# A change to a kernel

A Trainium2 kernel in raw Bass. Each change is traced through the code before it is run; then its result is given, and at the end why.

## The inputs

The reference program's inputs, by name, type and shape:

~~~text
x: float32 [4, 256, 64, 64]
L0_conv_qkv_w: float32 [768, 256, 1, 1]
L0_conv_qkv_g: float32 [768]
L0_conv_qkv_b: float32 [768]
L0_conv_qkv_m: float32 [768]
L0_conv_qkv_v: float32 [768]
L0_conv_proj_w: float32 [256, 256, 1, 1]
L0_conv_proj_g: float32 [256]
L0_conv_proj_b: float32 [256]
L0_conv_proj_m: float32 [256]
L0_conv_proj_v: float32 [256]
L0_conv_pe_w: float32 [256, 1, 7, 7]
L0_conv_pe_g: float32 [256]
L0_conv_pe_b: float32 [256]
L0_conv_pe_m: float32 [256]
L0_conv_pe_v: float32 [256]
L1_conv_w_off: float32 [27, 256, 3, 3]
L1_conv_b_off: float32 [27]
L1_conv_w_dcn: float32 [256, 256, 3, 3]
L1_conv_b_dcn: float32 [256]
~~~

## The kernel

This version passes the check below. Parts that the changes do not touch are left out, as marked.

~~~python
import numpy as np
import concourse.bass as bass
from concourse import mybir
from contextlib import ExitStack
F32 = mybir.dt.float32
F16 = mybir.dt.float16
I32 = mybir.dt.int32
ALU = mybir.AluOpType
ACT = mybir.ActivationFunctionType
AX = mybir.AxisListType
B, C, H, W = 4, 256, 64, 64
P = 128
KC = C // P
AREA = 4
NA = B * AREA
AN = H * W // AREA
HEADS, HD = 8, C // 8
HG, HQ = 2, 4
NT = AN // P
CH = AN // 512
GN_EPS, BN_EPS = 1e-5, 1e-5
SCALE = float(HD) ** -0.5
KS7 = 7
MS = 32.0
PAIRS = H // 2
TAPS = 9
GH, GW = H + 3, W + 4
REC = 2 * C
TE = 5
# ... lines 30 to 36 stand in the diff
        self.eng, self.sem, self.base, self.n = eng, sem, base, 0
    def did(self, ins):
        ins.then_inc(self.sem, 1)
        self.n += 1
        return self.n
    def wait(self, n=None):
        self.eng.wait_ge(self.sem, self.base + (self.n if n is None else n))
    def step(self, ins):
        self.did(ins)
        self.wait()
def build(nc, xa, consts, bn, vbn, wq, wv, wp, toe, woff, boff, basep, wd, bd, out):
    top = ExitStack()
    with top:
        def sb(ctx, name, shape, dt=F32):
            return ctx.enter_context(nc.sbuf_tensor(name, shape, dt))
        def pb(ctx, name, shape, dt=F32):
            return ctx.enter_context(nc.psum_tensor(name, shape, dt))
        def sem(name):
            return top.enter_context(nc.semaphore(name))
        s_gate = sem("s_pool_gate")
        ya_d = nc.dram_tensor("attn_out", (NA, P, KC, AN), F32).ap()
        v_d = nc.dram_tensor("v_pixel_major", (NA, P, NT, C), F32).ap()
        x1_d = nc.dram_tensor("x_after_layer0", (NA, P, KC, AN), F32).ap()
        rec_d = nc.dram_tensor("reciprocals", (HQ, AN), F32).ap()
        tab = nc.dram_tensor("gather_table", (B * GH * GW, REC), F32).ap()
# ... lines 62 to 66 left out
        gn = sb(top, "gn", [P, NA, 4])
        agg = sb(top, "agg", [P, B, KC, 2])
        mom = sb(top, "mom", [P, B, KC, 2])
        grp = sb(top, "grp", [P, B, KC, 2])
        rst = sb(top, "rst", [P, B, KC])
        tmp = sb(top, "tmp", [P, B, KC])
        epst = sb(top, "epst", [P, 1])
        def groupnorm_table(dve, ch, s_mom, s_avg, s_var, s_std, psum):
            ch.step(dve.tensor_tensor(tmp[:, :, :], agg[:, :, :, 0], agg[:, :, :, 0], ALU.mult))
            ch.step(dve.tensor_tensor(mom[:, :, :, 1], agg[:, :, :, 1], tmp[:, :, :], ALU.add))
# ... lines 77 to 85 left out
            for b in range(B):
                for k in range(KC):
                    dst = gn[:, b * AREA:(b + 1) * AREA, :]
                    ch.did(dve.tensor_copy(dst[:, :, 2 * k:2 * k + 1],
                                           tmp[:, b, k:k + 1].unsqueeze(1).broadcast_to([P, AREA, 1])))
                    ch.did(dve.tensor_copy(dst[:, :, 2 * k + 1:2 * k + 2],
                                           grp[:, b, k, 1:2].unsqueeze(1).broadcast_to([P, AREA, 1])))
            ch.wait()
        with ExitStack() as st:
            xs = sb(st, "xs", [P, 2, KC, AN])
            bst = sb(st, "bst", [P, AREA, KC, CH, 6])
            pst = pb(st, "pst", [P, B * KC * 2])
# ... lines 98 to 104 left out
            with nc.Block() as block:
                @block.sync
                def _(sp):
                    sp.dma_start(cst[:, :, :], consts).then_inc(s_cst, 16)
                    sp.dma_start(bns[:, :, :], bn).then_inc(s_cst, 16)
                    with sp.Fori(0, NA // 2) as i:
                        for h in range(2):
                            sp.wait_ge(s_used, i * 2 + h + 1)
                            sp.dma_start(xs[:, h, :, :], xa[bass.ds(i * 2 + h, 1)].rearrange(
                                "a p k n -> p (a k) n")).then_inc(s_x[h], 16)
                @block.vector
                def _(dve):
# ... lines 117 to 120 left out
                    dve.sem_inc(s_used, 2)
                    dve.wait_ge(s_cst, 32)
                    dve.tensor_scalar(bns[:, 3, :], bns[:, 3, :], BN_EPS, None, ALU.add).then_inc(s_bv, 1)
# ... lines 124 to 133 left out
                    with dve.Fori(0, B) as b:
                        lp = Chain(dve, s_ch, b * STEPS + first)
                        for a in range(AREA):
# ... lines 137 to 141 left out
                            dve.sem_inc(s_used, 1)
# ... lines 143 to 163 left out
        with ExitStack() as st:
# ... lines 165 to 201 left out
            s_mm = sem("s_max_scores")
# ... lines 203 to 207 left out
            s_fin, s_yo = sem("s_acc_copied"), sem("s_yo")
# ... lines 209 to 243 left out
            with nc.Block() as block:
                @block.sync
                def _(sp):
                    sp.dma_start(wqk[:, :, :, :], wq).then_inc(s_w, 16)
                    sp.dma_start(wvs[:, :, :], wv).then_inc(s_w, 16)
                    sp.dma_start(vrow[:, :, :], vbn.unsqueeze(0).broadcast_to([P, 4, C])).then_inc(s_w, 16)
                    def load_x(j):
                        src = xa[j:j + 1] if isinstance(j, int) else xa[bass.ds(j, 1)]
                        sp.dma_start(xin[:, :, :], src.rearrange("a p k n -> p (a k) n")).then_inc(s_xin, 16)
                    def stack(j, odd, g):
                        sp.wait_ge(s_hl, j * 4 + (2 * g + 2))
                        for h in range(HQ):
                            rows = slice(HD * h, HD * h + HD)
# ... lines 257 to 260 left out
                    def max_rows(j, odd, g):
                        sp.wait_ge(s_ms, j * (2 * HG) + (2 * g + 2))
                        for r, src in ((96, mhi), (97, mlo)):
                            sp.dma_start(qs2[r:r + 1, odd, g, :, :].rearrange("o h n -> o (h n)"),
                                         src[:, g, :]).then_inc(s_mrow[g], 16)
                    def store(dst, j, src, done):
                        to = dst[j:j + 1] if isinstance(j, int) else dst[bass.ds(j, 1)]
                        sp.dma_start(to.rearrange("a p t c -> p (a t) c"), src).then_inc(done, 16)
# ... lines 269 to 306 left out
                    sp.wait_ge(s_yo, NA * HG * CH)
                    store(ya_d, NA - 1, yo_all, s_out)
                    sp.wait_ge(s_out, 16 * NA)
                    sp.wait_ge(s_vout, 16 * NA)
                @block.gpsimd
                def _(gp):
                    gp.memset(ones[:, :], 1.0).then_inc(s_ready, 1)
                    def normalise(j):
                        src = gn[:, j:j + 1, :] if isinstance(j, int) else gn[:, bass.ds(j, 1), :]
                        gp.tensor_copy(cur[:, :], src.rearrange("p a s -> p (a s)")).then_inc(s_cur, 1)
                        gp.wait_ge(s_cur, j + 1)
                        gp.wait_ge(s_xin, j * 16 + 16)
                        gp.sem_inc(s_gate, 1)
                        for k in range(KC):
                            gp.tensor_scalar(xn[:, k, :], xin[:, k, :], cur[:, 2 * k:2 * k + 1],
                                             cur[:, 2 * k + 1:2 * k + 2], ALU.mult, ALU.add).then_inc(s_pn, 1)
                        gp.wait_ge(s_pn, j * KC + KC)
                        gp.sem_inc(s_xn, 1)
                    def add(i, g, m, h):
# ... lines 326 to 330 left out
                        gp.sem_inc(s_gate, 1)
                        gp.tensor_tensor(psum[:, g, h, :], pr[:, 0, h, :] if m == 1 else psum[:, g, h, :],
                                         pr[:, m % 2, h, :], ALU.add).then_inc(s_pa, 1)
                    def body(i, odd, first, last):
                        for g in range(HG):
                            for m in range(1, NT):
                                for h in range(HP):
                                    add(i, g, m, h)
                                if m == 1 and g == 0 and not last:
                                    gp.wait_ge(s_v, i * NT + NT)
                                    gp.sem_inc(s_gate, 1)
# ... lines 342 to 345 left out
                def _(act):
                    act.sem_inc(s_e, E0)
# ... lines 348 to 360 left out
                    def copy_num(i, g):
                        act.wait_ge(s_pv, i * (HG * NT) + ((g + 1) * NT + 1))
                        act.wait_ge(s_yo, i * (HG * CH) + g * CH)
                        for c in range(CH):
                            act.copy(num[:, c, :], acc[:, c, :]).then_inc(s_fin, 1)
# ... lines 366 to 402 left out
                def _(dve):
# ... lines 404 to 406 left out
                    dve.tensor_scalar(vrow[:, 3, :], vrow[:, 3, :], BN_EPS, None, ALU.add).then_inc(s_vs, 1)
# ... lines 408 to 415 left out
                    dve.sem_inc(s_ready, 1)
# ... lines 417 to 424 left out
                    def max_chunk(j, g, n):
                        dve.wait_ge(s_mm, mcount(j, g, n + 1))
# ... lines 427 to 440 left out
                    def add(i, g, m):
# ... lines 442 to 447 left out
                        dve.tensor_tensor(psum[:, g, h, :], pr[:, 0, h, :] if m == 1 else psum[:, g, h, :],
                                          pr[:, m % 2, h, :], ALU.add).then_inc(s_da, 1)
# ... lines 450 to 452 left out
                    def divide(i, g):
                        dve.wait_ge(s_fin, i * (HG * CH) + (g + 1) * CH)
# ... lines 455 to 500 left out
                def _(pe):
                    pe.wait_ge(s_ready, 2)
                    pe.sem_inc(s_pv, 1)
                    pe.sem_inc(s_den, 1)
# ... lines 505 to 532 left out
                    def max_unit(j, odd, g, n):
# ... lines 534 to 538 left out
                        pe.matmul(mring[n % 2][:, :], qs2[0:96, odd, g, h, t * P:(t + 1) * P],
                                  ks2[0:96, odd, g, h, c * 512:(c + 1) * 512], start=True, stop=True).then_inc(s_mm, 1)
# ... lines 541 to 556 left out
                    def weigh(i, g, m, c):
# ... lines 558 to 561 left out
                        if m == 0 and (g or not isinstance(i, int) or i):
                            pe.wait_ge(s_fin, i * (HG * CH) + (g * CH + c + 1 - CH))
# ... lines 564 to 569 left out
                    def denominators(i, g, last):
                        pe.wait_ge(s_pa, i * (HG * ADDS * HP) + (g + 1) * ADDS * HP)
                        pe.wait_ge(s_da, i * (HG * ADDS) + (g + 1) * ADDS)
                        for c in range(CH):
                            if g == 0 and c:
                                pe.wait_ge(s_tt, i * HG + 2)
                            elif last:
                                pe.wait_ge(s_dn, i * (HG * CH) + g * CH)
                            elif g:
# ... lines 579 to 586 left out
                    def body(i, odd, first, last):
                        for g in range(HG):
                            before = (i, 0) if g else (i - 1, 1)
                            for slot in range(SLOTS):
# ... lines 591 to 605 left out
                                if h % 2:
                                    if m:
                                        weigh(i, g, m - 1, h // 2)
                                    elif not (first and g == 0):
# ... lines 610 to 618 left out
                        max_unit(0, 0, 0, n)
                    max_transpose(0, 0, False)
                    over_areas(pe, body)
                    for c in range(CH):
                        weigh(NA - 1, 1, NT - 1, c)
                    denominators(NA - 1, 1, True)
        keep = ExitStack()
        top.enter_context(keep)
        va = sb(keep, "va", [P, B, PAIRS, C])
        with ExitStack() as st:
            tb = [sb(st, f"toep{n}", [P, TCH, TE, P]) for n in range(2)]
            vc = sb(st, "vc", [P, 2, TCH, B, PAIRS])
            s_vc = sem("s_vc")
            pc = [pb(st, f"pc{n}", [P, 4, B, PAIRS]) for n in range(4)]
            s_va, s_t = [sem("s_va0"), sem("s_va1")], [sem("s_t0"), sem("s_t1")]
# ... lines 634 to 648 stand in the diff
                            for r in range(2):
                                row = i * (2 * TCH * TE) + (r * C + n * TCH) * TE
# ... lines 651 to 660 stand in the diff
                    with pe.Fori(0, TURNS) as i:
                        for q in range(QUADS):
                            if q % (QUADS // 2) == 0:
                                pe.wait_ge(s_t[q // (QUADS // 2)], i * 32 + 32)
                                pe.wait_ge(s_vc, i * 2 + q // (QUADS // 2) + 1)
                            pe.wait_ge(s_te, i * QUADS + q + 1)
                            for c4 in range(4):
                                c = q * 4 + c4
                                for n, j in enumerate((0, -1, 1, -2, 2)):
                                    lo, hi = max(0, -j), PAIRS - max(0, j)
                                    mm = pe.matmul(
                                        pc[q][:, c4, :, lo:hi],
                                        tb[c // TCH][:, c % TCH, 2 - j, :],
                                        vc[:, c // TCH, c % TCH, :, lo + j:hi + j],
                                        start=n == 0, stop=n == 4, skip_group_check=True)
# ... lines 676 to 681 stand in the diff
                        with gp.Fori(half * TURNS // 2, (half + 1) * TURNS // 2) as i:
                            for n in range(2):
                                gp.wait_ge(s_tp, i * QUADS + (n + 1) * QUADS // 2)
                                gp.sem_inc(s_gate, 1)
                                gp.tensor_copy(vc[:, n, :, :, :].rearrange("p c b q -> p (b q) c"),
                                               va[:, :, :, bass.ds(i * (2 * TCH) + n * TCH, TCH)].rearrange(
                                                   "p b q c -> p (b q) c")).then_inc(s_vc, 1)
                def evac(eng, copy, odd):
                    with eng.Fori(0, TURNS) as i:
                        for q in range(odd, QUADS, 2):
                            eng.wait_ge(s_tp, i * QUADS + QUADS + q + 1)
                            eng.wait_ge(s_te, i * QUADS + q + 4)
                            copy(va[:, :, :, bass.ds(i * (2 * TCH) + q * 4, 4)].rearrange("p b q c -> p (b q) c"),
                                 pc[q][:, :, :, :].rearrange("p c b q -> p (b q) c")).then_inc(s_te, 1)
                @block.vector
                def _(dve):
                    dve.sem_inc(s_te, 4)
# ... lines 699 to 702 left out
        with ExitStack() as st:
            wpj = sb(st, "wpj", [P, KC, KC, P])
            pin = sb(st, "pin", [P, NT, C])
            ya = sb(st, "ya", [P, 2, KC, AN])
            xr = sb(st, "xr", [P, 2, KC, AN])
# ... lines 708 to 710 left out
            allst = sb(st, "allst", [P, NA, KC * CH * 6])
# ... lines 712 to 714 left out
            s_ya, s_xr = [sem("s_ya4a"), sem("s_ya4b")], [sem("s_xr4a"), sem("s_xr4b")]
            s_x1o = [sem("s_x1out_a"), sem("s_x1out_b")]
            s_pin, s_tr, s_pes, s_y = sem("s_pin"), sem("s_tr"), sem("s_pes"), sem("s_y4")
# ... lines 718 to 721 left out
            with nc.Block() as block:
                @block.sync
                def _(sp):
                    sp.dma_start(wpj[:, :, :, :], wp).then_inc(s_w, 16)
                    def area(ap, j):
                        return (ap[j:j + 1] if isinstance(j, int) else ap[bass.ds(j, 1)]).rearrange("a p k n -> p (a k) n")
                    def step(i, odd, more):
# ... lines 729 to 732 left out
                        sp.dma_start(area(x1_d, i), xr[:, odd, :, :]).then_inc(s_x1o[odd], 16)
                        if more:
                            sp.wait_ge(s_x1o[odd], i * 8 + (16 - 8 * odd))
                            sp.wait_ge(s_st, i * NTL + NTL)
                            sp.dma_start(xr[:, odd, :, :], area(xa, i + 2)).then_inc(s_xr[odd], 16)
                    for odd in range(2):
                        sp.dma_start(ya[:, odd, :, :], area(ya_d, odd)).then_inc(s_ya[odd], 16)
                        sp.dma_start(xr[:, odd, :, :], area(xa, odd)).then_inc(s_xr[odd], 16)
                    step(0, 0, True)
                    with sp.Fori(1, NA - 4, 2) as i:
                        step(i, 1, True)
                        step(i + 1, 0, True)
                    step(NA - 3, 1, True)
                    for i in (NA - 2, NA - 1):
                        step(i, i % 2, False)
                    for odd in range(2):
                        sp.wait_ge(s_x1o[odd], 16 * NA // 2)
                @block.gpsimd
                def _(gp):
                    vtile = va[:, :, :, :].rearrange("p b q c -> p (b q) c")
                    with gp.Fori(0, NA) as i:
                        gp.wait_ge(s_tr, i * NTL)
                        gp.sem_inc(s_gate, 1)
                        gp.tensor_copy(pin[:, :, :], vtile[:, bass.ds(i * NT, NT), :]).then_inc(s_pin, 1)
                @block.tensor
                def _(pe):
                    pe.wait_ge(s_w, 16)
                    def turn(j):
                        pe.wait_ge(s_pin, j + 1)
                        for n in range(NTL):
                            k, c = n // CH, n % CH
                            if not isinstance(j, int) or j:
                                pe.wait_ge(s_pes, j * NTL + (n + 1 - NTL))
                            for t in range(4):
                                mm = pe.transpose(ptr[n][:, t * P:(t + 1) * P],
                                                  pin[:, c * 4 + t, k * P:(k + 1) * P], flip)
                            mm.then_inc(s_tr, 1)
# ... lines 770 to 781 left out
                    turn(0)
                    over_areas(pe, step)
                    pe.wait_ge(s_mom, 1)
                    pe.matmul(ptr[0][:, 0:B * KC * 2], gavg, mom[:, :, :, :].rearrange("p b k s -> p (b k s)"),
                              start=True, stop=True).then_inc(s_avg, 1)
                @block.scalar
                def _(act):
                    def conv(j, odd):
                        for n in range(NTL):
                            k, c = n // CH, n % CH
                            act.wait_ge(s_tr, j * NTL + (n + 1))
                            if n == 0 and (not isinstance(j, int) or j > 1):
# ... lines 794 to 813 left out
                def _(dve):
                    def add_attention(j, odd):
                        dve.wait_ge(s_ya[odd], j * 8 + (16 - 8 * odd))
                        for n in range(NTL):
                            k, c = n // CH, n % CH
                            sl = slice(c * 512, (c + 1) * 512)
                            dve.wait_ge(s_pes, j * NTL + (n + 1))
                            dve.tensor_tensor(pes[:, odd, k, sl], pes[:, odd, k, sl], ya[:, odd, k, sl], ALU.add
                                              ).then_inc(s_y, 1)
                    def step(i, odd, first, last):
                        if not last:
                            add_attention(i + 1, 1 - odd)
                        dve.wait_ge(s_xr[odd], i * 8 + (16 - 8 * odd))
                        for n in range(NTL):
                            c, o = n // KC, n % KC
                            sl = slice(c * 512, (c + 1) * 512)
                            dve.wait_ge(s_pje, i * NTL + (n + 1))
                            dve.tensor_tensor(xr[:, odd, o, sl], pj[:, o, sl], xr[:, odd, o, sl], ALU.add
                                              ).then_inc(s_x1, 1)
                        for n in range(NTL):
# ... lines 834 to 837 left out
                            dve.bn_stats(bst[:, o, c, :], xr[:, odd, o, c * 512:(c + 1) * 512]).then_inc(s_st, 1)
                        dve.wait_ge(s_st, i * NTL + NTL)
                        row = allst[:, i:i + 1, :] if isinstance(i, int) else allst[:, bass.ds(i, 1), :]
                        dve.tensor_copy(row.rearrange("p a s -> p (a s)"),
                                        bst[:, :, :, :].rearrange("p k c s -> p (k c s)")).then_inc(s_ch, 1)
                    add_attention(0, 0)
                    over_areas(dve, step)
                    dve.wait_ge(s_ch, NA)
                    ch = Chain(dve, s_ch, NA)
                    for b in range(B):
                        for k in range(KC):
                            half = allst[:, b * AREA:(b + 1) * AREA, k * CH * 6:(k + 1) * CH * 6]
                            ch.did(dve.bn_aggr(agg[:, b, k, :], half.rearrange("p a (c s) -> p a c s", s=6)))
                    ch.wait()
                    groupnorm_table(dve, ch, s_mom, s_avg, s_var, s_std, ptr[0][:, 0:B * KC * 2])
        keep.close()
        idx = sb(top, "idx", [P, GROUPS + 1, UNITS], I32)
        wts = sb(top, "wts", [P, GROUPS + 1, UNITS, 4])
        with ExitStack() as st:
            NTB = H * W // P
# ... lines 858 to 864 stand in the diff
            xq = sb(st, "xq", [P, KC, AN])
            xp = sb(st, "xp", [P, 2, KC, H + 2, W + 2])
            s_xq, s_cv = sem("s_xq"), sem("s_curv5")
            pix = sb(st, "pix", [P, 2, NT, C])
            om = sb(st, "om", [P, 2, 512])
            omp = sb(st, "omp", [P, 2, 4, 4, 32])
            off = sb(st, "off", [P, 2, NTB, TAPS])
            pos = sb(st, "pos", [P, 2, NTB, TAPS])
            pint = sb(st, "pint", [P, 2, NTB, TAPS], I32)
            low = sb(st, "low", [P, 2, NTB, TAPS])
            fr = sb(st, "fr", [P, 2, NTB, TAPS])
            inv = sb(st, "inv", [P, 2, NTB, TAPS])
            msk = sb(st, "msk", [P, NTB, TAPS])
            lin = sb(st, "lin", [P, NTB, TAPS])
            ib = sb(st, "ib", [P, UNITS * 8], I32)
            wb = sb(st, "wb", [P, NTB // 4, UNITS, 4])
# ... lines 881 to 893 stand in the diff
                def _(sp):
                    sp.dma_start(wo[:, :, :, :], woff).then_inc(s_c, 16)
                    sp.dma_start(bo[:, :], boff).then_inc(s_c, 16)
# ... lines 897 to 911 stand in the diff
                            for r in range(2):
                                for up in range(2):
                                    first = ((16 * a + r + 1 + up) * GW + 2) * REC + (0 if up else C)
                                    dst = bass.AP(tab.tensor, b * (GH * GW * REC) + first,
                                                  [[REC, W], [2 * GW * REC, NT], [1, C]])
                                    sp.dma_start(dst, pix[W * r:W * r + W, a % 2, :, :]).then_inc(s_tab[a % 2], 16)
                            if last and a >= AREA - 2:
                                continue
                            sp.wait_ge(s_xp, b * (AREA * KC) + (a + 1) * KC)
                            sp.wait_ge(s_xq, b * (AREA * KC) + (a + 1) * KC)
                            j = b * AREA + (a + 2)
                            src = x1_d[j:j + 1] if last else x1_d[bass.ds(j, 1)]
                            sp.dma_start(xin[:, a % 2, :, :], src.rearrange("a p k n -> p (a k) n")
                                         ).then_inc(s_xin[a % 2], 16)
                    with sp.Fori(0, B - 1) as b:
                        areas(b, False)
# ... lines 928 to 937 stand in the diff
                        gp.memset(xp[:, :, :, 1:H + 1, x:x + 1].rearrange("p b k y x -> p (b k) y x"), 0.0).then_inc(s_z, 1)
                    gp.memset(idx[:, GROUPS:GROUPS + 1, :], 0).then_inc(s_z, 1)
                    gp.memset(wts[:, GROUPS:GROUPS + 1, :, :], 0.0).then_inc(s_z, 1)
                    gp.wait_ge(s_z, ZEROED)
                    with gp.Fori(0, B) as b:
                        gp.tensor_copy(cur[:, :], gn[:, bass.ds(b * AREA, 1), :].rearrange("p a s -> p (a s)")
                                       ).then_inc(s_cur, 1)
                        gp.wait_ge(s_cur, b + 1)
                        gp.sem_inc(s_gate, 1)
                        for a in range(AREA):
                            gp.wait_ge(s_xin[a % 2], b * 32 + (a // 2 + 1) * 16)
                            gp.wait_ge(s_pt, (b * AREA + a) * (NT // 2))
                            gp.sem_inc(s_gate, 1)
                            for k in range(KC):
                                gp.tensor_scalar(xq[:, k, :], xin[:, a % 2, k, :], cur[:, 2 * k:2 * k + 1],
                                                 cur[:, 2 * k + 1:2 * k + 2], ALU.mult, ALU.add).then_inc(s_xq, 1)
                        gp.wait_ge(s_xq, (b + 1) * (AREA * KC))
                        gp.sem_inc(s_gate, 1)
                @block.tensor
                def _(pe):
                    pe.wait_ge(s_c, 48)
                    pe.wait_ge(s_z, ZEROED)
                    def turn(b, a):
                        pe.wait_ge(s_xq, b * AK + (a + 1) * KC)
                        for h in range(NT // 2):
                            if a or not isinstance(b, int) or b:
                                pe.wait_ge(s_px, b * (AREA * NT // 2) + ((a - 1) * (NT // 2) + h + 1))
                            for t in range(2):
                                for k in range(KC):
                                    mm = pe.transpose(pt[h][:, t, k * P:(k + 1) * P],
                                                      xq[:, k, (2 * h + t) * P:(2 * h + t + 1) * P], ident)
                            mm.then_inc(s_pt, 1)
                    def step(i, odd, first, last):
                        pe.wait_ge(s_xp, i * AK + AK)
                        for a in range(AREA):
                            if not last:
                                turn(i + 1, a)
# ... lines 975 to 977 left out
                            for tap in range(TAPS):
                                ky, kx = tap // 3, tap % 3
                                for j in range(4):
                                    y0 = 8 * (4 * g + j) + ky
                                    mm = pe.matmul(po[g][32 * j:32 * j + 32, :], wo[:, k, tap, :],
                                                   xp[:, odd, k, y0:y0 + 8, kx:kx + W],
                                                   start=k == 0 and tap == 0, stop=k == KC - 1 and tap == TAPS - 1,
# ... lines 985 to 994 left out
                    for a in range(AREA):
                        turn(0, a)
                    over_areas(pe, step, B)
                @block.scalar
                def _(act):
                    act.wait_ge(s_c, 48)
                    def area(b, odd, a):
                        if a == 0:
                            later = not isinstance(b, int) or b > 0
                            if later:
                                act.wait_ge(s_xp, b * AK)
                            act.copy(curv[:, odd, :], (gn[:, bass.ds(b * AREA, 1), :] if later else gn[:, 0:1, :]
                                                       ).rearrange("p a s -> p (a s)")).then_inc(s_cv, 1)
                            act.wait_ge(s_cv, b + 1)
                            if not isinstance(b, int) or b > 1:
                                act.wait_ge(s_om, b * 2 - 2)
                        act.wait_ge(s_xin[a % 2], b * 32 + (a // 2 + 1) * 16)
                        for k in range(KC):
                            act.activation(xp[:, odd, k, 1 + 16 * a:17 + 16 * a, 1:1 + W],
                                           xin[:, a % 2, k, :].rearrange("p (y x) -> p y x", x=W), ACT.Identity,
                                           bias=curv[:, odd, 2 * k + 1:2 * k + 2],
                                           scale=curv[:, odd, 2 * k:2 * k + 1]).then_inc(s_xp, 1)
                        if a >= 2 or not isinstance(b, int) or b:
                            act.wait_ge(s_tab[a % 2], b * 128 + a // 2 * 64)
                        for h in range(NT // 2):
                            act.wait_ge(s_pt, b * (AREA * NT // 2) + (a * (NT // 2) + h + 1))
# ... lines 1021 to 1035 left out
                    for a in range(AREA):
                        area(0, 0, a)
                    over_areas(act, step, B)
                    masks(B - 1)
                @block.vector
                def _(dve):
                    dve.wait_ge(s_c, 48)
                    dve.wait_ge(s_z, ZEROED)
                    STEPS = 21
                    with dve.Fori(0, B) as b:
# ... lines 1046 to 1052 left out
                        ch.did(dve.tensor_copy(off[:, 0, :, :], flat[:, :, 0:2 * TAPS:2]))
                        ch.did(dve.tensor_copy(off[:, 1, :, :], flat[:, :, 1:2 * TAPS:2]))
                        ch.did(dve.tensor_copy(msk[:, :, :], flat[:, :, 2 * TAPS:3 * TAPS]))
                        ch.wait()
                        dve.sem_inc(s_mi, 1)
                        whole = lambda x: x[:, :, :, :].rearrange("p a t k -> p (a t k)")
                        ch.step(dve.tensor_tensor(whole(pos), whole(off), whole(bpos), ALU.add))
# ... lines 1060 to 1065 left out
                        ch.step(dve.tensor_scalar(whole(inv), whole(fr), -1.0, 1.0, ALU.mult, ALU.add))
                        ch.step(dve.scalar_tensor_tensor(lin[:, :, :], low[:, 0, :, :], float(GW), low[:, 1, :, :],
                                                         ALU.mult, ALU.add))
                        dve.wait_ge(s_mk, b + 1)
                        ch.step(dve.tensor_scalar(
                            ib[:, :].rearrange("p (g k t) -> p g t k", g=8, t=4),
                            lin[:, :, :].rearrange("p (g t) k -> p g t k", t=4),
                            float(2 * GW + 2), None, ALU.add))
# ... lines 1074 to 1081 left out
                        ch.did(dve.tensor_copy(idx[:, bass.ds(b * 8, 8), :].rearrange("p g u -> p (g u)"), ib[:, :]))
                        ch.did(dve.tensor_copy(
                            wts[:, bass.ds(b * 8, 8), :, :].rearrange("p g u n -> p (g u n)"),
# ... lines 1085 to 1088 left out
            with nc.Block() as block:
                @block.vector
                def _(dve):
                    for b in range(1, B):
                        part = idx[:, b * 8:(b + 1) * 8, :].rearrange("p g u -> p (g u)")
                        dve.tensor_scalar(part, part, float(b * GH * GW), None, ALU.add).then_inc(s_ib, 1)
                    dve.wait_ge(s_ib, B - 1)
        with ExitStack() as st:
            wds = sb(st, "wds", [P, KC, TAPS, C])
            bds = sb(st, "bds", [P, KC])
            idc = sb(st, "idc", [P, 2, UNITS], I32)
            wtc = sb(st, "wtc", [P, 2, UNITS, 4])
            gat = sb(st, "gat", [P, RING, 4, C])
            NP = 4
            pa = sb(st, "pa", [P, NP, C])
            pb1 = sb(st, "pbb1", [P, NP, C])
            pb2 = sb(st, "pb2", [P, NP, C])
            sm = sb(st, "sm", [P, NP, C])
            smt = sb(st, "smt", [P, 3, KC, 512])
            xr = sb(st, "xr6", [P, KC, 512])
            ob = sb(st, "ob", [P, 2, KC, 512])
            ptr = [pb(st, f"ptr6_{n}", [P, 2, KC, P]) for n in range(3)]
            pac = [[pb(st, f"pac{n}_{o}", [P, 512]) for o in range(KC)] for n in range(2)]
            s_w, s_ids, s_idr = sem("s_wd"), sem("s_ids"), sem("s_ids_ready")
            s_g = [sem(f"s_gather{r}") for r in range(RING)]
            s_p0, s_c, s_sm = sem("s_p0"), sem("s_corner"), sem("s_sampled")
            s_tr, s_te, s_mm, s_fin = sem("s_tr6"), sem("s_tr6_evac"), sem("s_mm6"), sem("s_fin6")
# ... lines 1116 to 1121 stand in the diff
                    sp.dma_start(wds[:, :, :, :], wd).then_inc(s_w, 16)
                    sp.dma_start(bds[:, :], bd).then_inc(s_w, 16)
                    with sp.Fori(0, IT) as i:
                        for e in range(2):
                            sp.wait_ge(s_fin, (i * 2 + e + 2) * KC)
                            sp.dma_start(xr[:, :, :], x1_d[bass.ds(i, 1), :, :, e * 512:(e + 1) * 512].rearrange(
                                "a p k n -> p (a k) n")).then_inc(s_xr, 16)
                            sp.wait_ge(s_fin, (i * 2 + e + 3) * KC)
                            sp.dma_start(out[bass.ds(i, 1), :, :, e * 512:(e + 1) * 512].rearrange(
                                "a p k n -> p (a k) n"), ob[:, e, :, :]).then_inc(s_o[e], 16)
                    for e in range(2):
                        sp.wait_ge(s_o[e], 16 * IT)
                @block.gpsimd
                def _(gp):
                    with gp.Fori(0, IT) as i:
                        for e in range(2):
                            gp.wait_ge(s_idr, i * 2 + e + 1)
                            gp.sem_inc(s_gate, 1)
                            for u in range(UNITS):
                                n = e * UNITS + u
                                gp.wait_ge(s_sm, i * (2 * UNITS) + n + 1)
                                gp.sem_inc(s_gate, 1)
                                r = u % RING
                                gp.indirect_dma_start(
                                    gat[:, r, :, :].rearrange("p q c -> p (q c)"), None, tab,
                                    bass.IndirectOffsetOnAxis(ap=idc[:, e, u:u + 1], axis=0)).then_inc(s_g[r], 16)
                @block.scalar
                def _(act):
                    act.sem_inc(s_te, 3)
                    with act.Fori(0, IT) as i:
                        def evac(e, q):
                            n = e * PAIRS6 + q
                            tap, half = q // 2, q % 2
                            act.wait_ge(s_tr, i * (2 * PAIRS6) + n + 3)
                            if half == 0:
                                act.wait_ge(s_mm, (i * 2 + e) * TAPS + tap + 1)
                            act.copy(smt[:, tap % 3, :, 256 * half:256 * half + 256].rearrange(
                                "p k (t n) -> p t k n", t=2), ptr[n % 3][:, :, :, :]).then_inc(s_te, 1)
                        for e in range(2):
                            act.wait_ge(s_idr, i * 2 + e + 1)
                            for u in range(UNITS):
                                n = e * UNITS + u
                                act.wait_ge(s_g[u % RING], (i * 2 + e) * (UNITS // RING) * 16 + (u // RING + 1) * 16)
                                act.wait_ge(s_sm, i * (2 * UNITS) + n + 1 + RING - NP)
                                act.activation(pa[:, n % NP, :], gat[:, u % RING, 0, :], ACT.Copy,
                                               scale=wtc[:, e, u, 0:1]).then_inc(s_p0, 1)
                                if u % 2 and u >= 3:
                                    evac(e, u // 2 - 1)
                            evac(e, PAIRS6 - 1)
                @block.vector
                def _(dve):
                    dve.sem_inc(s_sm, RING)
                    dve.sem_inc(s_fin, 2 * KC)
                    dve.wait_ge(s_w, 32)
                    def fetch(e, g):
                        dve.tensor_copy(idc[:, e, :], idx[:, bass.ds(g, 1), :].rearrange("p g u -> p (g u)")
                                        ).then_inc(s_ids, 1)
                        dve.tensor_copy(wtc[:, e, :, :], wts[:, bass.ds(g, 1), :, :].rearrange(
                            "p g u n -> p (g u) n")).then_inc(s_ids, 1)
# ... lines 1181 to 1222 stand in the diff
                    pe.sem_inc(s_tr, 2)
                    pe.sem_inc(s_mm, 3)
                    with pe.Fori(0, IT) as i:
                        def product(e, tap):
                            pe.wait_ge(s_te, i * (2 * PAIRS6) + e * PAIRS6 + 2 * tap + 2 + 3)
                            if tap == 0:
                                pe.wait_ge(s_fin, (i * 2 + e + 1) * KC)
                            for o in range(KC):
                                for k in range(KC):
                                    mm = pe.matmul(pac[e][o][:, :], wds[:, k, tap, o * P:(o + 1) * P],
                                                   smt[:, tap % 3, k, :], start=tap == 0 and k == 0,
                                                   stop=tap == TAPS - 1 and k == KC - 1)
                            mm.then_inc(s_mm, 1)
                        for e in range(2):
                            for q in range(PAIRS6):
                                n = e * PAIRS6 + q
                                pe.wait_ge(s_sm, i * (2 * UNITS) + 2 * n + 2 + RING)
                                pe.wait_ge(s_te, i * (2 * PAIRS6) + n + 1)
# ... lines 1241 to 1244 left out
                                mm.then_inc(s_tr, 1)
                                if q >= 2 and q % 2 == 0:
                                    product(e, q // 2 - 1)
                            product(e, TAPS - 1)
def kernel(x, **w):
# ... lines 1250 to 1254 left out
    ch = np.arange(C)
# ... lines 1256 to 1259 left out
    def rows(v):
# ... lines 1261 to 1265 left out
    wq = np.stack([wqkv[:, qi].reshape(C, HG, P), wqkv[:, ki].reshape(C, HG, P)], 2)
    toe = np.zeros((2, C, TE, 2 * P), np.float32)
    for r in range(2):
        for e in range(2 * TE):
            if 0 <= 7 - e + r < KS7:
                toe[r, :, e // 2, 2 * (W - 4) + e % 2:2 * (W - 4 + KS7) + e % 2:2] = g[L0 + "pe_w"][:, 0, 7 - e + r, :]
    order = np.zeros((P, P), np.float32)
    for q in range(P):
        order[q, q % 2 * W + W - 1 - q // 2] = 1
    woff = np.zeros((C, TAPS, 32), np.float32)
    woff[:, :, :3 * TAPS] = g[L1 + "w_off"].reshape(3 * TAPS, C, TAPS).transpose(1, 2, 0)
    boff = np.zeros((4, 32, 1), np.float32)
    boff[:, :3 * TAPS, 0] = g[L1 + "b_off"]
    ident = np.eye(P, dtype=np.float32)
    gavg = np.kron(np.eye(P // 8), np.full((8, 8), 1 / 8)).astype(np.float32)
    p, t, k = np.ogrid[:P, :H * W // P, :TAPS]
    basep = np.stack([2 * t + p // W + k // 3 - 1, p % W + k % 3 - 1 + 0 * t], 1).astype(np.float32)
    arrays = dict(
        xa=x.reshape(B, KC, P, AREA, AN).transpose(0, 3, 2, 1, 4).reshape(NA, P, KC, AN),
# ... lines 1285 to 1287 left out
        wq=rows(wq).reshape(P, KC, 4, P),
        wv=rows(wqkv[:, vi]),
        wp=rows(g[L0 + "proj_w"][:, :, 0, 0].T).reshape(P, KC, KC, P),
        toe=toe,
        woff=rows(woff),
        boff=boff.reshape(P, 1),
        basep=basep,
        wd=rows(g[L1 + "w_dcn"].reshape(C, C, TAPS).transpose(1, 2, 0)),
# ... lines 1296 to 1301 left out
    args["out"] = nc.dram_tensor("out", (NA, P, KC, AN), F32, kind="ExternalOutput").ap()
# ... lines 1303 to 1305 left out
    return y.reshape(B, AREA, P, KC, AN).transpose(0, 3, 2, 1, 4).reshape(B, C, H, W)
~~~

## The check

Each version is built for the chip and then run in the instruction-level simulator with its race detector on. The run must end, and the outputs must be finite and agree with the reference within bounds. A version can fail by a data race, a semaphore race, a deadlock, NaN or inf, wrong values, a read of memory that it has not written, or a refusal by the build. The simulator fills memory that was never written with NaN and refuses most reads of bytes that still belong to an earlier tile. The race detector takes semaphore waits and drains, with what follows from them, as order. Queue order serves between TensorE's matmuls and transposes, except in the row-tile case below; on another engine it does not order a compute instruction's write after an earlier compute instruction's read, whatever the distance. It also counts as data races, when nothing orders them, two engines on one PSUM bank and 32-partition quadrant, reads included; two matmuls from different row tiles of one tiling mode into one bank and quadrant; and two Pool instructions in which different Q7 cores both read or both write the same 16 partitions, the cores being counted from each operand's start partition. A wait on an engine's compute instruction covers its earlier compute instructions. Most reads of SBUF or PSUM bytes last written under another tensor's name are refused, padding included.

## Change 1, to the kernel above

~~~diff
--- before.py
+++ after.py
@@ -30,7 +30,7 @@
 TCH = 8
 UNITS = TAPS * 4
 GROUPS = B * H * W // 512
-RING = 6
+RING = 12
 QB, KB, PEB, PJB = 0, 2, 4, 6
 class Chain:
     def __init__(self, eng, sem, base=0):
@@ -634,15 +634,20 @@
             s_tp, s_te = sem("s_toep_mm"), sem("s_toep_evac")
             QUADS = 2 * TCH // 4
             TURNS = C // (2 * TCH)
+            VT = TURNS // 2 - 1
+            zero = sb(st, "zero", [P, REC])
+            s_z0, s_zd = sem("s_zero"), sem("s_zero_dma")
             with nc.Block() as block:
                 @block.sync
                 def _(sp):
-                    def load_v(half):
+                    def load_v(half, a):
                         cs = slice(half * P, half * P + P)
-                        for a in range(NA):
-                            t0 = a % AREA * NT
-                            sp.dma_start(va[:, a // AREA, t0:t0 + NT, cs], v_d[a, :, :, cs]).then_inc(s_va[half], 16)
-                    load_v(0)
+                        src = v_d[a:a + 1, :, :, cs] if isinstance(a, int) else v_d[bass.ds(a, 1), :, :, cs]
+                        rows = slice(a * NT, a * NT + NT) if isinstance(a, int) else bass.ds(a * NT, NT)
+                        sp.dma_start(va[:, :, :, :].rearrange("p b q c -> p (b q) c")[:, rows, cs],
+                                     src.rearrange("a p t c -> p (a t) c")).then_inc(s_va[half], 16)
+                    for a in range(NA):
+                        load_v(0, a)
                     def blocks(i):
                         for n in range(2):
                             sp.wait_ge(s_tp, i * QUADS + (n + 1) * QUADS // 2)
@@ -651,10 +656,34 @@
                                 src = bass.AP(toe.tensor, row * (2 * P), [[2, W], [2 * P, TCH * TE], [1, P]])
                                 sp.dma_start(tb[n][W * r:W * r + W, :, :, :].rearrange("p c e w -> p (c e) w"),
                                              src).then_inc(s_t[n], 16)
+                    def borders(b, part):
+                        row = b * (GH * GW)
+                        def put(pixel, to, step, n, width):
+                            dst = bass.AP(tab.tensor, row * REC + (pixel * REC + to), [[step * REC, n], [1, width]])
+                            sp.dma_start(dst, zero[0:n, 0:width]).then_inc(s_zd, 16)
+                        if part == 0:
+                            put(0, 0, 1, GW, REC)
+                            put((GH - 1) * GW, 0, 1, GW, REC)
+                            put(GW + 2, 0, 1, W, C)
+                            put((GH - 2) * GW + 2, C, 1, W, C)
+                        else:
+                            for x in (0, 1, GW - 2, GW - 1):
+                                put(GW + x, 0, GW, GH - 2, REC)
                     blocks(0)
-                    load_v(1)
-                    with sp.Fori(1, TURNS) as i:
+                    for a in range(NA - 2 * (VT - 1), NA):
+                        load_v(1, a)
+                    with sp.Fori(1, VT) as i:
                         blocks(i)
+                        for n in range(2):
+                            load_v(1, i * 2 + (n - 2))
+                    sp.wait_ge(s_z0, 1)
+                    with sp.Fori(0, B) as b:
+                        for part in range(2):
+                            blocks(b * 2 + (VT + part))
+                            borders(b, part)
+                    with sp.Fori(VT + 2 * B, TURNS) as i:
+                        blocks(i)
+                    sp.wait_ge(s_zd, 16 * 8 * B)
                 @block.tensor
                 def _(pe):
                     pe.sem_inc(s_tp, QUADS)
@@ -676,6 +705,7 @@
                             mm.then_inc(s_tp, 1)
                 @block.gpsimd
                 def _(gp):
+                    gp.memset(zero[:, :], 0.0).then_inc(s_z0, 1)
                     for half in range(2):
                         gp.wait_ge(s_va[half], 16 * NA)
                         gp.sem_inc(s_gate, 1)
@@ -858,7 +888,6 @@
             wo = sb(st, "wo", [P, KC, TAPS, 32])
             bo = sb(st, "bo", [P, 1])
             bpos = sb(st, "bpos", [P, 2, NTB, TAPS])
-            zero = sb(st, "zero", [P, REC])
             xin = sb(st, "xin5", [P, 2, KC, AN])
             cur = sb(st, "cur5", [P, 4])
             curv = sb(st, "curv5", [P, 2, 4])
@@ -881,13 +910,13 @@
             pt = [pb(st, f"pt{n}", [P, 2, C]) for n in range(4)]
             po = [pb(st, f"po{n}", [P, 512]) for n in range(2)]
             px = [pb(st, f"px{n}", [P, 4, P]) for n in range(2)]
-            s_c, s_z, s_zd = sem("s_c5"), sem("s_zero"), sem("s_zero_dma")
+            s_c, s_z = sem("s_c5"), sem("s_zero5")
             s_xin, s_tab = [sem("s_xin5a"), sem("s_xin5b")], [sem("s_tab_a"), sem("s_tab_b")]
             s_xp, s_pt, s_px = sem("s_xp"), sem("s_pt"), sem("s_pix")
             s_om, s_ome, s_omt, s_omp = sem("s_om"), sem("s_om_evac"), sem("s_om_t"), sem("s_omp")
             s_mi, s_mk, s_cur = sem("s_mask_in"), sem("s_mask"), sem("s_cur5")
             s_ch = sem("s_chain5")
-            ZEROED = 7
+            ZEROED = 6
             AK = AREA * KC
             with nc.Block() as block:
                 @block.sync
@@ -897,15 +926,6 @@
                     sp.dma_start(bpos[:, :, :, :], basep).then_inc(s_c, 16)
                     for a in range(2):
                         sp.dma_start(xin[:, a, :, :], x1_d[a]).then_inc(s_xin[a], 16)
-                    sp.wait_ge(s_z, 1)
-                    t4 = tab.rearrange("(b y x) r -> b y x r", b=B, y=GH)
-                    for b in range(B):
-                        for yy in (0, GH - 1):
-                            sp.dma_start(t4[b, yy, :, :], zero[0:GW, :]).then_inc(s_zd, 16)
-                        sp.dma_start(t4[b, 1, 2:2 + W, 0:C], zero[0:W, 0:C]).then_inc(s_zd, 16)
-                        sp.dma_start(t4[b, GH - 2, 2:2 + W, C:REC], zero[0:W, 0:C]).then_inc(s_zd, 16)
-                        for x in (0, 1, GW - 2, GW - 1):
-                            sp.dma_start(t4[b, 1:GH - 1, x, :], zero[0:GH - 2, :]).then_inc(s_zd, 16)
                     def areas(b, last):
                         for a in range(AREA):
                             sp.wait_ge(s_px, b * (AREA * NT // 2) + (a + 1) * (NT // 2))
@@ -928,10 +948,8 @@
                     areas(B - 1, True)
                     for a in range(2):
                         sp.wait_ge(s_tab[a], 16 * 4 * NA // 2)
-                    sp.wait_ge(s_zd, 16 * 8 * B)
                 @block.gpsimd
                 def _(gp):
-                    gp.memset(zero[:, :], 0.0).then_inc(s_z, 1)
                     for y in (0, H + 1):
                         gp.memset(xp[:, :, :, y, :], 0.0).then_inc(s_z, 1)
                     for x in (0, W + 1):
@@ -1116,6 +1134,7 @@
             s_xr, s_o = sem("s_xr6"), [sem("s_out6a"), sem("s_out6b")]
             PAIRS6 = UNITS // 2
             IT = GROUPS // 2
+            PER = UNITS // RING * 16
             with nc.Block() as block:
                 @block.sync
                 def _(sp):
@@ -1181,42 +1200,54 @@
                     fetch(0, 0)
                     dve.wait_ge(s_ids, 2)
                     dve.sem_inc(s_idr, 1)
-                    with dve.Fori(0, IT) as i:
+                    def finish(i, e):
+                        dve.wait_ge(s_xr, i * 32 + (e * 16 + 16))
+                        if not isinstance(i, int) or i:
+                            dve.wait_ge(s_o[e], i * 16)
+                        dve.wait_ge(s_mm, i * (2 * TAPS) + ((e + 1) * TAPS + 3))
+                        for o in range(KC):
+                            dve.scalar_tensor_tensor(ob[:, e, o, :], pac[e][o][:, :], bds[:, o:o + 1],
+                                                     xr[:, o, :], ALU.add, ALU.add).then_inc(s_fin, 1)
+                    def turn(i):
                         for e in range(2):
-                            fetch(1 - e, i * 2 + e + 1)
-                            dve.wait_ge(s_ids, (i * 2 + e) * 2 + 4)
-                            dve.sem_inc(s_idr, 1)
                             for q in range(PAIRS6):
                                 n0 = e * UNITS + 2 * q
-                                c0 = i * (4 * UNITS) + 2 * n0
+                                c0 = 2 * n0
                                 for s in range(2):
                                     n, u = n0 + s, 2 * q + s
                                     dve.wait_ge(s_g[u % RING],
-                                                (i * 2 + e) * (UNITS // RING) * 16 + (u // RING + 1) * 16)
-                                    dve.wait_ge(s_p0, i * (2 * UNITS) + n + 1)
+                                                i * (2 * PER) + (e * PER + (u // RING + 1) * 16))
+                                    dve.wait_ge(s_p0, i * (2 * UNITS) + (n + 1))
                                     dve.scalar_tensor_tensor(pb1[:, n % NP, :], gat[:, u % RING, 1, :],
                                                              wtc[:, e, u, 1:2], pa[:, n % NP, :],
                                                              ALU.mult, ALU.add).then_inc(s_c, 1)
                                 for s in range(2):
                                     n, u = n0 + s, 2 * q + s
-                                    dve.wait_ge(s_c, c0 + s + 1)
+                                    dve.wait_ge(s_c, i * (4 * UNITS) + (c0 + s + 1))
                                     dve.scalar_tensor_tensor(pb2[:, n % NP, :], gat[:, u % RING, 2, :],
                                                              wtc[:, e, u, 2:3], pb1[:, n % NP, :],
                                                              ALU.mult, ALU.add).then_inc(s_c, 1)
-                                dve.wait_ge(s_tr, i * (2 * PAIRS6) + n0 // 2 + 1)
+                                dve.wait_ge(s_tr, i * (2 * PAIRS6) + (n0 // 2 + 1))
                                 for s in range(2):
                                     n, u = n0 + s, 2 * q + s
-                                    dve.wait_ge(s_c, c0 + s + 3)
+                                    dve.wait_ge(s_c, i * (4 * UNITS) + (c0 + s + 3))
                                     dve.scalar_tensor_tensor(sm[:, n % NP, :], gat[:, u % RING, 3, :],
                                                              wtc[:, e, u, 3:4], pb2[:, n % NP, :],
                                                              ALU.mult, ALU.add).then_inc(s_sm, 1)
-                            dve.wait_ge(s_sm, i * (2 * UNITS) + (e + 1) * UNITS + RING)
-                            dve.wait_ge(s_xr, i * 32 + e * 16 + 16)
-                            dve.wait_ge(s_o[e], i * 16)
-                            dve.wait_ge(s_mm, (i * 2 + e + 1) * TAPS + 3)
-                            for o in range(KC):
-                                dve.scalar_tensor_tensor(ob[:, e, o, :], pac[e][o][:, :], bds[:, o:o + 1],
-                                                         xr[:, o, :], ALU.add, ALU.add).then_inc(s_fin, 1)
+                                if q == 2:
+                                    dve.wait_ge(s_sm, i * (2 * UNITS) + (e * UNITS + RING))
+                                    fetch(1 - e, i * 2 + (e + 1))
+                                if q == 3:
+                                    dve.wait_ge(s_ids, i * 4 + (e * 2 + 4))
+                                    dve.sem_inc(s_idr, 1)
+                                if q == 3 and e:
+                                    finish(i, 0)
+                                elif q == 3 and not (isinstance(i, int) and i == 0):
+                                    finish(i - 1, 1)
+                    turn(0)
+                    with dve.Fori(1, IT) as i:
+                        turn(i)
+                    finish(IT - 1, 1)
                 @block.tensor
                 def _(pe):
                     pe.wait_ge(s_w, 32)
~~~

### Trace

1. The hunks in order.
 - `RING = 12` alters `gat`, the list `s_g`, and the primes of `s_sm`.
 - The Toeplitz phase gains `VT`, `zero`, `s_z0` and `s_zd`. `load_v` takes one area. Half 1 of `va` is loaded partly ahead of, and partly inside, an SP loop, and border DMAs to `tab` move here.
 - Pool gains a memset of `zero`.
 - The offsets phase loses `zero`, its memset, its DMAs and its final wait. `ZEROED` becomes 6 and its semaphore is renamed.
 - The sampling phase gets `PER`, `finish`, `turn`, and `fetch` moved to q == 2.

2. Constants. C = 256, TCH = 8, so TURNS = 256 // 16 = 16, QUADS = 4 and VT = 16 // 2 - 1 = 7. NA = 16 and NT = 8. UNITS = 36, so UNITS // RING = 3 exactly and PER = 48.

3. Does the flattened row in `load_v` address the same bytes? Formerly it was `va[:, a // AREA, t0:t0 + NT, cs]` with t0 = a % 4 * 8. The flat row is (a // 4) * 32 + (a % 4) * 8 = 8a, which equals `a * NT`. For a = 5 both give row 40. The addressing is right for integer and register a.

4. Half 0: `for a in range(NA): load_v(0, a)` issues 16 DMAs, each +16 on `s_va[0]`, total 256. Pool's `gp.wait_ge(s_va[half], 16 * NA)` is 256, met only by all of them. Closed.

5. Half 1: which areas does each loop load? The static part is `for a in range(NA - 2 * (VT - 1), NA)`. With VT = 7, 2 * 6 = 12, so the range is 4 to 15: 12 DMAs. The loop is `with sp.Fori(1, VT) as i` with `load_v(1, i * 2 + (n - 2))`. i = 1 gives a = 0, 1; i = 3 gives 4, 5; i = 6 gives 10, 11. That is 12 DMAs over areas 0 to 11. Areas 4 to 11 are written twice, and `s_va[1]` receives 24 * 16 = 384, while Pool waits for 256. The split that covers each area once would have the static part begin at 12; the printed bound is 4.

6. Is the second write of area 4 ordered after the first? Both go from SP to `va` rows 32 to 39, columns 128 to 255. Between them SP executes `blocks(1)` to `blocks(3)`, whose waits are on `s_tp`. The increments of `s_tp` come from PE, which waits on `s_t`, `s_vc` and `s_te`. `s_vc` in turns 0 to 7 comes from Pool with half = 0, which of the two `s_va` semaphores has waited on `s_va[0]` only. No wait on `s_va[1]` stands anywhere before the second write. The Trainium skill's DMA page says two DMAs through one engine or queue are not ordered, and that only the completion semaphore orders them. So the two writes to the same bytes are unordered, on every schedule.

7. What of the reader? Pool at half = 1 waits for `s_va[1]` >= 256, which any 16 DMAs' worth of increments out of 24 can supply. It then copies columns 128 onward from `va`, and the evacuations write those columns back. The remaining eight DMAs have no wait before that. For example, the DMAs for areas 8 to 11 at i = 5 and 6 are unordered with Pool's read of those rows at turn 8. In time they probably land earlier, and they carry the same values, so the numbers would stay right unless one landed after an evacuation. The same wait is also one that different increments can meet, a semaphore fault beside the data race, but it comes later in the run: Pool reaches it after eight turns, the repeated write at i = 3.

8. Borders. The turns covered are 0, 1 to 6, 7 + 2b + part = 7 to 14, then `Fori(15, 16)`: 16 turns, each once. `put` runs four times in each part, thus 8 per b and 32 in all; `sp.wait_ge(s_zd, 16 * 8 * B)` = 512 matches. Pool memsets `zero` first, and SP waits `s_z0` >= 1 before the first border. Row GH - 1 = 66 and row 0 are full; row 1 gets its first half and row 65 its second, pixels 2 to 65; columns 0, 1, 66, 67 cover rows 1 to 65. These are disjoint and the same as the removed set.

9. Phase 5: the remaining memsets are two y, two x, `idx` and `wts`: six, matching `ZEROED = 6`. The `s_z` wait of SP went with the border DMAs, and the wait on `s_zd` now ends the earlier block. Closed.

10. Space. In the Toeplitz phase `va` is 131072 bytes, `tb` 40960, `vc` 8192, `zero` 2048: 182272, well below the limit of about 208 KiB with small top tensors. In sampling `gat` is 12 * 4 * 256 * 4 = 49152, and the listed tensors with `idx` and `wts` come to about 134 KB. Both fit.

11. Sampling ring. Gather n waits `s_sm` >= 72i + n + 1 with prime 12, so unit n - 12 is finished before its slot is overwritten. ScalarE waits n + 1 + 8, so unit n - 4 is done, matching NP = 4. Gather counts: for e = 1, u = 35, i = 0, the wait is 48 + 48 = 96, the sixth use of slot 11. Consistent.

12. Moved `fetch`: at q == 2 the wait `s_sm` >= 72i + 36e + 12 means all units of the previous group are finished, so the old `idc` and `wtc` rows have no readers left: ScalarE's reads lie behind `s_p0`, and the gathers' behind `s_g`. `s_idr` for the next group rises at q == 3, long before that group's first use.

13. Moved `finish`: `finish(i, 0)` at e = 1, q = 3 waits `s_mm` >= 18i + 9 + 3, which PE reaches after `product(0, 8)`, fed by units already sampled. `product(e, 0)` needs `s_fin` >= (2i + e + 1) * 2 with prime 4, so only the finish two groups earlier. No cycle appears. `xr` loads wait on `s_fin` in the same order as before.

14. Weighing. The sampling and border parts hold. The half-1 load writes areas 4 to 11 twice with no wait between, which is met first and does not depend on timing. The excess increments on `s_va[1]` form a second fault, met later. Wrong values are unlikely, since the data are identical. The forecast is a data race on `va`, with a semaphore race as the nearest alternative.

Verdict before the run: it fails with a data race (chance of passing: 6 in 100).

### Result

The version passed the check.

## Why change 1 passed

A near version failed with a data race:

~~~text
RaceCondition: Single-core race (core 0)
WRITE(wtc) without proper synchronization with prior op READ(wtc) which is DVE instruction #3283, but this WRITE is only synchronized with DVE instructions through #3282.
[cut]
~~~

From that version to this one:

~~~diff
--- before.py
+++ after.py
@@ -1211,7 +1211,4 @@
                     def turn(i):
                         for e in range(2):
-                            fetch(1 - e, i * 2 + (e + 1))
-                            dve.wait_ge(s_ids, i * 4 + (e * 2 + 4))
-                            dve.sem_inc(s_idr, 1)
                             for q in range(PAIRS6):
                                 n0 = e * UNITS + 2 * q
@@ -1238,4 +1235,10 @@
                                                              wtc[:, e, u, 3:4], pb2[:, n % NP, :],
                                                              ALU.mult, ALU.add).then_inc(s_sm, 1)
+                                if q == 2:
+                                    dve.wait_ge(s_sm, i * (2 * UNITS) + (e * UNITS + RING))
+                                    fetch(1 - e, i * 2 + (e + 1))
+                                if q == 3:
+                                    dve.wait_ge(s_ids, i * 4 + (e * 2 + 4))
+                                    dve.sem_inc(s_idr, 1)
                                 if q == 3 and e:
                                     finish(i, 0)
~~~

The place that could most easily break is the moved `fetch`, which overwrites `wtc[:, 1 - e]`. With `finish` postponed, the old group-end wait `(e + 1) * UNITS + RING` on `s_sm` is gone. At q == 2 the replacement is `dve.wait_ge(s_sm, i * (2 * UNITS) + (e * UNITS + RING))`. DVE primes `s_sm` with 12, so 72i + 36e + 12 means every unit of the preceding groups is finished, including the last `scalar_tensor_tensor` that reads `wtc[:, e, u, 3:4]`. The near version fetches at the top of the group without that wait. Its message says the write to `wtc` is synchronized only through #3282, while the read is #3283. In the near version no wait on DVE covers a group's last two `sm` operations, which read `wtc[:, e, u, 3:4]`, before that write. The deciding rule, from the check, is that queue order on DVE does not order a write after an earlier read.

The double load of `va` areas 4 to 11 also holds. `load_v(1, 4)` follows `blocks(3)`, whose `s_tp` waits need turn 2; PE there waited for the full `s_t` counts of `blocks(2)`, issued after the static loads. The check says that a wait on an engine's compute instruction covers its earlier compute instructions; that a wait for the full count of SP's later DMAs takes in SP's earlier DMAs is inferred from the pass. The DMA page agrees here: 64-partition transfers use 16 engines, and each strongly ordered increment lands after that engine's earlier writes.

On a chip. No chip run of this version is shown, and a pass in the simulator leaves that open.

The trace in hindsight. Step 6 went wrong. It named `s_tp`, `s_t` and PE, then closed on "No wait on `s_va[1]` stands anywhere", assuming that only that semaphore could order the two loads. Following `pe.wait_ge(s_t[q // (QUADS // 2)], i * 32 + 32)` for turn 2 shows that loads issued before `blocks(2)` have landed. The cited rule, that one queue does not order DMAs, holds here for the bare issue order of the two writes, not for a full count reached on all 16 engines.

Step 7 repeats the error. Pool's first copy of half 1 waits for `s_tp` >= 34. Less the prime of 4, that is 30, which lies in turn 7. Turn 7 needs `blocks(7)`, issued after the last repeated load, so the repeats land before the read. The claimed semaphore fault is not present in the passing version either: the first 16 loads of half 1 are areas 4 to 15 and 0 to 3, and before that wait Pool's turn 7 already waited for `s_tp` >= 32, so for turn 6 and for `blocks(6)`, issued after all 16. Step 14 rests on both errors and falls with them.

The count in step 5 is right; the loads are redundant, not unordered. Step 12 did close the real risk with the right line.

To carry over. When a DMA rewrites bytes, follow every full semaphore count between the two transfers, including those of later DMAs of the same queue on the same 16 engines, before calling them unordered. When a group-end wait moves with postponed work, check which later write still needs it.
